# A change to a kernel

A Trainium2 kernel in raw Bass. Each change is traced through the code before it is run; then its result is given, and at the end why.

## The inputs

From the reference program:

~~~python
kernel_name = 'mk_adaln_attn_ffn_d1_seqx_r4_14e385'
~~~

The reference program's inputs, by name, type and shape:

~~~text
x: float32 [4, 512, 512]
fside_BxSxS_0: float32 [4, 512, 512]
cond_512: float32 [4, 128]
L0_cond_w: float32 [512]
L0_cond_u: float32 [512]
L0_attn_w_qkv: float32 [1536, 512]
L0_attn_w_o: float32 [512, 512]
L0_cond2_w: float32 [512]
L0_cond2_u: float32 [512]
L0_ffn_w_gate: float32 [2048, 512]
L0_ffn_w_up: float32 [2048, 512]
L0_ffn_w_down: float32 [512, 2048]
~~~

## The kernel

This version passes the check below. Parts that the changes do not touch are left out, as marked.

~~~python
import math
from contextlib import ExitStack
import concourse.bass as bass
from concourse import mybir
P = 128
ALU = mybir.AluOpType
ACT = mybir.ActivationFunctionType
AX_X = mybir.AxisListType.X
F32 = mybir.dt.float32
F32R = mybir.dt.float32r
BF16 = mybir.dt.bfloat16
FP8 = mybir.dt.float8e4
# ... lines 13 to 24 left out
KEEP_BINADE = 1.0 - 2.0 ** -9
# ... lines 26 to 32 left out
def adaln_attention_ffn(nc, x, fside, cond, w1, u1, w2, u2, w_qkv, w_o, w_gate, w_up, w_down, out):
    B, _, CJ, T = x.shape
    C = CJ * P
    HD = 32
    GROUPS = C // P
    HG = P // HD
    TT = T // P
    F = w_gate.shape[2]
    FJ = F // P
    FC = FJ // 4
# ... lines 43 to 51 left out
    SCALE = HD ** -0.5
    nc.disable_value_cache = True
    with ExitStack() as ctx:
        def sb(name, shape, dt):
            return ctx.enter_context(nc.sbuf_tensor(name, shape, dt))
        def sem(name):
            return ctx.enter_context(nc.semaphore(name))
        wqkv = sb("wqkv", [P, CJ, 3 * C], F32)
        wo = sb("wo", [P, GROUPS, C], F32)
        gate_q = sb("gate_q", [P, CJ, F], BF16)
        up_q = sb("up_q", [P, CJ, F], BF16)
# ... lines 63 to 69 stand in the diff
        pick = sb("pick", [P, HG, P], BF16)
        pickf = sb("pickf", [P, HG], F32)
        tf = sb("tf", [P, B], F32)
        tf2 = sb("tf2", [P, B], F32)
        wu = sb("wu", [P, 4, CJ], F32)
        ew = sb("ew", [P, 2, CJ], F32)
        decay_all = sb("decay_all", [P, B, 2 * CJ], F32)
        omd2_all = sb("omd2_all", [P, B, 2 * CJ], F32)
# ... lines 78 to 84 left out
        ek = sb("ek", [P, T], F32)
        late_unit = 2 * CJ + 1
        ekv = sb("ekv", [P, T], F32)
        eu = sb("eu", [P, T], F32)
        fn = sb("fn", [P, T], F32)
        fd = sb("fd", [P, T], F32)
        num = sb("num", [P, T], F32)
        den = sb("den", [P, T], F32)
# ... lines 93 to 100 stand in the diff
        rsum = sb("rsum", [P, T], F32)
        negmax = sb("negmax", [P, 2, TT, HG], F32)
        negmax_hl = sb("negmax_hl", [P, 2, TT, 2, HG], BF16)
        maxrow = sb("maxrow", [P, 2, T], BF16)
        HT = HG * T
        region_at = (nc.sbuf_base + 31) // 32 * 32
        region = sb("region", [P, 4 * HT + HG * P_LEN], F32)
        def cut(at, n, dt, pattern=None, **sizes):
# ... lines 109 to 111 left out
        stacks = nc.alloc_sbuf_tensor_at("stacks", [P, 4, HG, T], F32R, offset=region_at)
# ... lines 113 to 137 left out
        pair_e = rows[:, 6, :].bitcast(BF16).rearrange("p (j t) -> p j t", j=2)
        size = rows[:, 0, :].bitcast(BF16).rearrange("p (j t) -> p j t", j=2)
        tile_e = rsum[:, :].bitcast(BF16)[:, 0:T]
        top2 = rows[:, 6, :].bitcast(BF16).rearrange("p (j t) -> p j t", j=2)
# ... lines 142 to 144 left out
        last_q = [spare[c // 2][:, 4 * T * (c % 2):4 * T * (c % 2) + 4 * T].rearrange("p (j t) -> p j t", j=4) for c in range(FC)]
        last_q16 = rows[:, 2:4, :].rearrange("p j t -> p (j t)").bitcast(BF16).rearrange("p (j t) -> p j t", j=4)
# ... lines 147 to 160 left out
        h_in = sem("h_in")
# ... lines 162 to 176 left out
        tanh_ready = sem("tanh_ready")
# ... lines 178 to 181 left out
        qk_high = sem("qk_high")
        qk_rest = sem("qk_rest")
        qk_low = sem("qk_low")
        stacked = [[sem(f"stacked{s}_{i}") for i in range(HG)] for s in range(2)]
# ... lines 186 to 188 left out
        raw_copied = sem("raw_copied")
# ... lines 190 to 206 left out
        iq_ready = sem("iq_ready")
        rounded_8 = sem("rounded_8")
# ... lines 209 to 223 left out
        def qk_banks(g):
            return (bank[6:8], bank[4:6], bank[6:8], bank[6:8])[g]
# ... lines 226 to 254 left out
            return bank[5 + 2 * (n % 2)][:, :].rearrange("p (i t) -> p i t", i=2)
        def stack(eng, b, g, first, last):
            s, at = g % 2, at_stack[g % 2]
            if b == 0 and g == 1:
                eng.wait_ge(quartered, 2 * WC + FC)
            eng.wait_ge(qk_low, b * LOWS + (2, 4, 5, 6)[g])
            for i in range(first, last):
# ... lines 262 to 271 stand in the diff
            sp.sem_inc(down_ready, 1)
            sources = [(w, c) for w in (w_gate, w_up) for c in range(WC)]
            for n, (w, c) in enumerate(sources):
                if n >= 4:
                    sp.wait_ge(quartered, n - 3)
                sp.dma_start(landing(n), w[:, :, 512 * c:512 * c + 512]).then_inc(chunk_in[n % 4], 16)
                if n == 0:
                    for j in range(2):
                        sp.dma_start(kt[:, j, :], fside[0, :, j, :]).then_inc(k_in[j], 16)
                if n == 2:
                    sp.dma_start(h[:, :, :], x[0]).then_inc(h_in, 16)
                if n == 3:
                    sp.dma_start(wqkv[:, :, :], w_qkv).then_inc(weights_in, 16)
                    sp.dma_start(wo[:, :, :], w_o).then_inc(weights_in, 16)
                    sp.dma_start(xt[:, :, :], x[0]).then_inc(x_in, 16)
            for c in range(FC):
                n = 2 * WC + c
                sp.wait_ge(quartered, n - 3)
                sp.dma_start(landing(n), w_down[:, 4 * c:4 * c + 4, :]).then_inc(chunk_in[n % 4], 16)
            def turn(b, more):
                sp.wait_ge(down_ready, 1 + b)
                stack(sp, b, 1, 0, 2)
                if b:
                    sp.wait_ge(stored, b * (16 * CJ))
                    sp.dma_start(xt[:, :, :], x[b]).then_inc(x_in, 16)
# ... lines 297 to 306 stand in the diff
                    if more:
                        sp.dma_start(out[b, :, j, :], xt[:, j, :]).then_inc(stored, 16)
                    else:
                        pair, mine = slice(2 * (j % 2), 2 * (j % 2) + 2), columns_of(j // 2)
                        sp.dma_start(out[b, :, pair, mine], xt[:, pair, mine]).then_inc(stored, 16)
            sp.wait_ge(setup, SETUP_STEPS)
            sp.wait_ge(quartered, 2 * WC + 2)
            stack(sp, 0, 0, 0, 2)
            for b in range(B):
                turn(b, b + 1 < B)
            sp.wait_ge(weights_in, 32)
            sp.wait_ge(stored, B * (16 * CJ))
        @block.gpsimd
        def _(pool):
# ... lines 321 to 329 left out
            nc.gpsimd.affine_select(out=ident[:, :], in_=ident[:, :], compare_op=ALU.not_equal, fill=1.0,
                                    base=0, pattern=[[-1, P]], channel_multiplier=1).then_inc(made, 1)
            nc.gpsimd.affine_select(out=hide_kq[:, :], in_=hide_kq[:, :], compare_op=ALU.is_ge, fill=MASKED,
                                    base=0, pattern=[[1, P]], channel_multiplier=-1).then_inc(made, 1)
            nc.gpsimd.affine_select(out=hide_qk[:, :], in_=hide_qk[:, :], compare_op=ALU.is_ge, fill=MASKED,
                                    base=0, pattern=[[-1, P]], channel_multiplier=1).then_inc(made, 1)
            nc.gpsimd.affine_select(out=pickf[:, :], in_=pickf[:, :], compare_op=ALU.not_equal, fill=1.0,
                                    base=0, pattern=[[-1, HG]], channel_multiplier=1).then_inc(made, 1)
            for i, r in enumerate((BLOCK // CJ, BLOCK // FJ)):
                nc.gpsimd.affine_select(out=members[i], in_=members[i], compare_op=ALU.is_ge, fill=0.0,
                                        base=0, pattern=[[1, P]], channel_multiplier=-r).then_inc(made, 1)
            pool.wait_ge(made, 14)
            for i, r in enumerate((BLOCK // CJ, BLOCK // FJ)):
                nc.gpsimd.affine_select(out=members[i], in_=members[i], compare_op=ALU.is_ge, fill=0.0,
                                        base=r - 1, pattern=[[-1, P]], channel_multiplier=r).then_inc(made, 1)
            nc.gpsimd.affine_select(out=pickf[:, :], in_=pickf[:, :], compare_op=ALU.not_equal, fill=1.0,
                                    base=-HG, pattern=[[-1, HG]], channel_multiplier=1).then_inc(made, 1)
            pool.wait_ge(setup, SETUP_STEPS)
            pool.wait_ge(quartered, 2 * WC + 2)
            stack(pool, 0, 0, 2, HG)
            for b in range(B):
                pool.wait_ge(down_ready, 1 + b)
                stack(pool, b, 1, 2, HG)
# ... lines 353 to 359 stand in the diff
            def table(n):
                nc.scalar.add_instruction(mybir.InstLoadActFuncSet(name=nc.get_next_instruction_name(), act_func_set_id=n))
            def magnitudes(n):
                act.wait_ge(chunk_in[n % 4], 16 * (n // 4) + 16)
                nc.scalar.activation(rounded(n), landing(n), ACT.Abs, scale=KEEP_BINADE).then_inc(mag_ready, 1)
            def cap_exp(b, u):
                if not live(b, u):
# ... lines 367 to 376 left out
                nc.scalar.activation(exp_tile(b, u), k, ACT.Relu, scale=-1.0, bias=EXP_CAP).then_inc(capped, 1)
                act.wait_ge(capped, U + 1)
                nc.scalar.activation(exp_tile(b, u), exp_tile(b, u), ACT.Exp, scale=-1.0, bias=EXP_CAP).then_inc(ek_ready, 1)
# ... lines 380 to 388 left out
            def weigh(b, u, f):
# ... lines 390 to 394 left out
                nc.scalar.activation(tile[:, 0:T - 1], tile[:, 0:T - 1], ACT.Copy,
                                     scale=omd2_all[:, batch_of(b, u), CJ * second + j:CJ * second + j + 1]).then_inc(weighted, 1)
# ... lines 397 to 415 left out
            def inverse(b, u):
# ... lines 417 to 420 left out
                nc.scalar.activation(rec[:, :], rec[:, :], ACT.Exp, scale=-1.0,
# ... lines 422 to 428 left out
            table(6)
# ... lines 430 to 432 left out
            nc.scalar.activation(ew[:, :, :], ew[:, :, :], ACT.Exp, scale=-1.0).then_inc(exp_w, 1)
            act.wait_ge(setup, 1)
            nc.scalar.activation(tf[:, :], tf[:, :], ACT.Exp, scale=-1.0).then_inc(exp_w, 1)
# ... lines 436 to 439 left out
            nc.scalar.activation(two_root_gain[:, :], half_ln_gain[:, :], ACT.Exp, scale=0.5).then_inc(exp_w, 1)
            act.wait_ge(exp_w, 5)
            nc.scalar.activation(half_ln_gain[:, :], half_ln_gain[:, :], ACT.Copy, scale=0.5).then_inc(exp_w, 1)
            def copy_values(b, tiles):
                for t in tiles:
                    act.wait_ge(v_ready, b * TT + VALUE_ORDER.index(t) + 1)
                    nc.scalar.activation(v_sb[:, t, :], value_bank(t)[:, :], ACT.Copy).then_inc(v_copied, 1)
            def high_parts(b, g):
                if b or g:
                    for head in stacked[(g - 1) % 2]:
                        act.wait_ge(head, b * (STACK_INC * GROUPS // 2) + STACK_INC * ((g + 1) // 2))
# ... lines 451 to 457 stand in the diff
                act.wait_ge(raw_copied, 2 * b + 2)
                for g in (2, 3):
                    nc.scalar.activation(high_rows[g - 2], raw_rows[g - 2], ACT.Copy).then_inc(qk_high, 1)
            def low_parts(b, g):
# ... lines 462 to 468 stand in the diff
            def copy_maxima(b, g):
                act.wait_ge(mt_ready, b * GROUPS + g + 1)
                if g >= 2:
                    act.wait_ge(st_ready, b * (GROUPS * UNITS) + (g - 1) * UNITS)
                nc.scalar.activation(maxrow[0:2 * HG, g % 2, :], bank[2][0:2 * HG, :], ACT.Copy).then_inc(mt_copied, 1)
            def exps(b, g, first, last):
                for n in range(first, last):
                    i, tiles = n // PER_HEAD, KEY_TILES[n % PER_HEAD]
                    columns = sum(CAUSAL[t] for t in tiles)
                    act.wait_ge(st_ready, b * (GROUPS * UNITS) + g * UNITS + n + 1)
                    nc.scalar.activation(probs[:, i, P_AT[tiles[0]]:P_AT[tiles[0]] + columns],
                                         bank[4 + n % 2][:, 0:columns], ACT.Exp,
                                         scale=SCALE).then_inc(p_ready, 1)
            def sizes(b, f):
# ... lines 483 to 488 left out
                nc.scalar.activation(size, inter[:, 2 * f:2 * f + 2, :], ACT.Abs, scale=KEEP_BINADE).then_inc(abs_ready, 1)
# ... lines 490 to 494 left out
            def part_sizes(b, n):
# ... lines 496 to 502 left out
                nc.scalar.activation(size[:, :, columns_of(part)], inter[:, 2 * f:2 * f + 2, columns_of(part)], ACT.Abs,
                                     scale=KEEP_BINADE).then_inc(abs_ready, 1)
            def widen(b, n):
                act.wait_ge(rounded_8, b * FC + n + 1)
                if n >= 2:
                    act.wait_ge(iq_ready, b * FC + n - 1)
                nc.scalar.activation(wide[n % 2], eighths[n % 2], ACT.Copy).then_inc(widened, 1)
            def sum_reciprocal(b, g):
                act.wait_ge(pv_ready, b * GROUPS + g + 1)
                nc.scalar.activation(rsum[:, :], bank[7][:, :], ACT.Ln).then_inc(rsum_ready, 1)
                act.wait_ge(rsum_ready, b * (2 * GROUPS) + 2 * g + 1)
                nc.scalar.activation(rsum[:, :], rsum[:, :], ACT.Exp, scale=-1.0).then_inc(rsum_ready, 1)
            def turn(b, more):
                high_parts(b, 1)
                low_parts(b, 1)
                load_k(b, 1)
# ... lines 519 to 529 stand in the diff
                load_k(b, 2)
                reciprocals(b, 2)
                own_exp(b, 3)
                exps(b, 0, 8, 12)
# ... lines 534 to 546 stand in the diff
                load_k(b, 3)
                floored(b, 3)
                exps(b, 1, 3, 4)
                logarithm(b, 3)
                exps(b, 1, 4, 5)
                inverse(b, 3)
                exps(b, 1, 5, 6)
                own_exp(b, 4)
                exps(b, 1, 6, 9)
                weigh(b, 4, 0)
# ... lines 557 to 565 stand in the diff
                logarithm(b, 4)
                inverse(b, 4)
                exps(b, 2, 2, 3)
                own_exp(b, 5)
                exps(b, 2, 3, 4)
                weigh(b, 5, 0)
                weigh(b, 5, 1)
                exps(b, 2, 4, 9)
                cap_exp(b, 6)
                exps(b, 2, 9, 12)
# ... lines 576 to 585 stand in the diff
                exps(b, 3, 6, 12)
                load_k(b, 6)
                reciprocals(b, 6)
                own_exp(b, 7)
                sum_reciprocal(b, 3)
                load_late_k(b)
                weigh(b, 7, 0)
                weigh(b, 7, 1)
# ... lines 594 to 598 left out
                table(18)
                for j in range(CJ):
                    at = (slice(j, j + 1), whole) if more else (slice(2 * (j % 2), 2 * (j % 2) + 2), columns_of(j // 2))
                    act.wait_ge(x2_ready, b * CJ + j + 1)
                    nc.scalar.activation(tanh2[:, at[0], at[1]], xt[:, at[0], at[1]], ACT.Tanh, scale=0.5).then_inc(tanh2_ready, 1)
                if more:
                    copy_values(b + 1, (2, 3))
# ... lines 606 to 632 left out
                if more:
                    table(6)
# ... lines 635 to 637 left out
                    for n in range(FC):
                        widen(b, n)
                    copy_raw(b + 1, 3)
            def block_scales(n):
                act.wait_ge(spread, n + 1)
                for out, factor in ((scale_b, 0.25), (top_b[n % 2], E2M1_MAX / 2), (bottom_b[n % 2], -E2M1_MAX / 2)):
                    nc.scalar.activation(out, bank[2][:, :], ACT.Copy, scale=factor).then_inc(scaled, 1)
            def block_copy(n):
                blocks = P // per_block(n)
                act.wait_ge(gathered, n + 1)
                nc.scalar.activation(block_rows[0:blocks, :], bank[1][0:blocks, :], ACT.Copy).then_inc(block_copied, 1)
            def whole_steps(n):
# ... lines 650 to 654 left out
                nc.scalar.activation(steps_w, low, ACT.Copy).then_inc(quartered, 1)
# ... lines 656 to 661 left out
            for n in range(2 * WC):
# ... lines 663 to 681 left out
                if n == 0:
                    table(0)
                    act.wait_ge(h_in, 16)
                    nc.scalar.activation(h[:, :, :], h[:, :, :], ACT.Tanh, scale=0.5).then_inc(tanh_ready, 1)
                    table(6)
            for n in range(2 * WC + 2, 2 * WC + FC):
# ... lines 688 to 691 left out
            copy_values(0, (2, 3))
            block_copy(2 * WC)
            block_scales(2 * WC)
            for n in range(2 * WC, 2 * WC + FC):
# ... lines 696 to 703 left out
            act.wait_ge(quartered, 2 * WC + FC)
# ... lines 705 to 714 left out
        def spread_top(ch, groups, mine=whole):
            step = 1
            top, moved = top_e[:, mine], moved_e[:, mine]
# ... lines 718 to 722 left out
        def act_scales(ch, groups, mine=whole):
            spread_top(ch, groups, mine)
            top = top_e[:, mine]
            ch.link(nc.vector.tensor_scalar(top, top, SMALLEST, LARGEST, ALU.max, ALU.min))
            nc.vector.tensor_scalar(scale_b[:, mine], top, 8.0, None, ALU.mult)
            ch.link(nc.vector.tensor_scalar(inv[:, mine].bitcast(U16), top.bitcast(U16), -1.0, float(250 << 7), ALU.mult, ALU.add))
        def round_acts(ch, src, dst, clamped=q16, mine=whole):
            carry()
            ch.link(nc.vector.tensor_tensor(q8[:, :, mine], src, over(inv[:, mine]), ALU.mult, saturate=False))
            carry()
            ch.link(nc.vector.tensor_scalar(clamped[:, :, mine], q8[:, :, mine], E2M3_MAX / 64, -E2M3_MAX / 64, ALU.min, ALU.max))
            return nc.vector.tensor_tensor(dst, clamped[:, :, mine], over(scale_b[:, mine]), ALU.mult)
        def top_magnitude(ch, n, first):
# ... lines 736 to 738 left out
            if first:
                last = nc.vector.tensor_tensor(top_e, pair_e[:, 0, :], pair_e[:, 1, :], ALU.max)
            else:
                ch.link(nc.vector.tensor_tensor(pair_e[:, 0, :], pair_e[:, 0, :], pair_e[:, 1, :], ALU.max))
                last = nc.vector.tensor_tensor(top_e, top_e, pair_e[:, 0, :], ALU.max)
            if n < 2 * WC or n == 2 * WC + FC - 1:
# ... lines 745 to 770 left out
        def _(dve):
# ... lines 772 to 775 left out
            nc.vector.tensor_scalar(less_ident[:, :], ident[:, :], -1.0, None, ALU.mult)
# ... lines 777 to 798 left out
            def forward(b, u, f):
                if not live(b, u):
                    return
                U = unit(b, u)[2]
                d = decay(b, u)
                if f == 0:
                    dve.wait_ge(ek_ready, U + 1)
                    if U:
                        dve.wait_ge(num_ready, U)
                    if b >= 0 and u == late_unit:
                        dve.wait_ge(k_in[u % 2], k_loaded(b, u))
                    nc.vector.tensor_tensor(ekv[:, :], exp_tile(b, u), kt[:, u % 2, :], ALU.mult).then_inc(ekv_ready, 1)
                    nc.vector.tensor_tensor_scan(fd[:, :], d.to_broadcast([P, T]), exp_tile(b, u), 0.0, ALU.mult, ALU.add).then_inc(fwd_ready, 1)
                else:
                    dve.wait_ge(ekv_ready, U + 1)
                    nc.vector.tensor_tensor_scan(fn[:, :], d.to_broadcast([P, T]), ekv[:, :], 0.0, ALU.mult, ALU.add).then_inc(fwd_ready, 1)
            def backward(b, u, f):
                if not live(b, u):
                    return
                second, j, U = unit(b, u)
                if U and f == 0:
                    dve.wait_ge(divided, U)
                    if U > CJ or U % (2 * CJ):
                        dve.wait_ge(h_ready, U // (2 * CJ) * CJ + min(U % (2 * CJ), CJ))
                tile, dst = ((fd, den), (fn, num))[f]
                dve.wait_ge(weighted, 2 * U + f + 1)
                dve.wait_ge(fwd_ready, 2 * U + f + 1)
                nc.vector.tensor_tensor_scan(dst[:, ::-1], decay(b, u).to_broadcast([P, T]), tile[:, ::-1],
                                             0.0, ALU.mult, ALU.add).then_inc(bwd_ready, 1)
            def add_own(b, u):
                if not live(b, u):
                    return
                U = unit(b, u)[2]
                dve.wait_ge(eu_ready, U + 1)
                nc.vector.scalar_tensor_tensor(ekv[:, :], eu[:, :], CAPPED_EXP, kt[:, u % 2, :], ALU.min, ALU.mult).then_inc(euv_ready, 1)
                dve.wait_ge(bwd_ready, 2 * U + 1)
                nc.vector.scalar_tensor_tensor(den[:, :], eu[:, :], CAPPED_EXP, den[:, :], ALU.min, ALU.add).then_inc(summed, 1)
                dve.wait_ge(euv_ready, U + 1)
                dve.wait_ge(bwd_ready, 2 * U + 2)
                nc.vector.tensor_tensor(num[:, :], num[:, :], ekv[:, :], ALU.add).then_inc(num_ready, 1)
            def finish(b, u):
# ... lines 840 to 852 left out
                if not second:
                    dve.wait_ge(tanh_ready, n + 1)
# ... lines 855 to 861 left out
            forward(-1, CJ, 0)
            for n in range(2 * WC):
# ... lines 864 to 867 left out
                if n == 0:
                    forward(-1, CJ, 1)
                if n + 1 < 2 * WC:
                    block_maxima(ch, n + 1)
                if n % 2 == 0:
                    backward(-1, u, 0)
                    backward(-1, u, 1)
                    add_own(-1, u)
                else:
                    forward(-1, u + 1, 0)
                    forward(-1, u + 1, 1)
# ... lines 879 to 881 left out
            for c in range(FC):
                top_magnitude(ch, first + c, c == 0)
                if c < 2:
                    backward(-1, 8, c)
                elif c == 2:
                    add_own(-1, 8)
            block_maxima(ch, first)
            finish(-1, 8)
            for k, c in enumerate(ROUNDING):
                sum_weights(ch, first + k, first, landing(first + c), rounded(first + c))
                if k == 0:
                    forward(-1, 9, 0)
                    forward(-1, 9, 1)
                else:
                    round_weights(ch, first + k - 1, first, rounded(first + ROUNDING[k - 1]))
            backward(-1, 9, 0)
            round_weights(ch, first + FC - 1, first, rounded(first + ROUNDING[-1]))
            wq_done.append(ch.n)
            def maxima(b, g, k):
                n = (b * GROUPS + g) * SLOTS + k
                t, heads = slot_tiles(k)
                at = 2 * (k % 2)
                w = P * (t + 1)
                dve.wait_ge(s_ready, n + 1)
                if g >= 2 and k == 0:
                    dve.wait_ge(mt_ready, b * GROUPS + g - 1)
                o = negmax[:, g % 2, t, heads[0]:heads[-1] + 1]
                if len(heads) == HG:
                    o = o.rearrange("p (b i) -> p b i", b=2)
                    scored = banks[:, at:at + 2, 0:2 * w].rearrange("p b (i w) -> p b i w", i=2)
                else:
                    scored = banks[:, at:at + 2, 0:w]
                nc.vector.tensor_reduce(o, scored, AX_X, ALU.max, negate=True).then_inc(max_taken, 1)
# ... lines 915 to 921 left out
            def late_lows(b):
                for g in (2, 3):
                    dve.wait_ge(qk_high, b * HIGHS + 3 + g)
                    nc.vector.tensor_tensor(raw_rows[g - 2].bitcast(F32R), raw_rows[g - 2], high_rows[g - 2].bitcast(F32),
                                            ALU.subtract).then_inc(qk_low, 1)
# ... lines 927 to 942 left out
            def round_8(b, n):
                if n == 0:
                    carry()
                nc.vector.tensor_tensor(eighths[n % 2], inter[:, 4 * ROUNDING[n]:4 * ROUNDING[n] + 4, :], over(inv[:, :]),
                                        ALU.mult, saturate=False).then_inc(rounded_8, 1)
            def clamp_and_scale(qc, b, n):
                dve.wait_ge(widened, b * FC + n + 1)
                qc.link(nc.vector.tensor_scalar(wide[n % 2], wide[n % 2], E2M3_MAX / 64, -E2M3_MAX / 64, ALU.min, ALU.max))
                nc.vector.tensor_tensor(inter_q[ROUNDING[n]], wide[n % 2], over(scale_b[:, :]), ALU.mult).then_inc(iq_ready, 1)
# ... lines 952 to 958 left out
            def part_top(b, n):
                part, f = n // (FJ // 2), n % (FJ // 2)
                at = b * (FJ // 2) + n
                mine = columns_of(part)
# ... lines 963 to 965 left out
                if f:
                    nc.vector.tensor_tensor(top2[:, :, mine], top2[:, :, mine], size[:, :, mine], ALU.max).then_inc(tops, 1)
                else:
                    nc.vector.tensor_copy(top2[:, :, mine], size[:, :, mine]).then_inc(tops, 1)
            def part_scales(qc, b, part):
                mine = columns_of(part)
                dve.wait_ge(tops, b * (FJ // 2) + (part + 1) * (FJ // 2))
                qc.link(nc.vector.tensor_tensor(top_e[:, mine], top2[:, 0, mine], top2[:, 1, mine], ALU.max))
                qc.link(nc.vector.tensor_scalar(top_e[:, mine].bitcast(U16), top_e[:, mine].bitcast(U16), 0x7F80, None, ALU.bitwise_and))
                act_scales(qc, BLOCK // FJ, mine)
            def part_round(qc, part, c):
                mine = columns_of(part)
                round_acts(qc, inter[:, 4 * c:4 * c + 4, mine], last_q[c][:, :, mine], last_q16, mine).then_inc(iq_ready, 1)
# ... lines 979 to 999 left out
            def part_inputs(qc, part):
                mine = columns_of(part)
                round_acts(qc, ratio2[:, :, mine], xq[:, :, mine], last_q16, mine).then_inc(xq_ready, 1)
            def last_ffn(qc, b):
# ... lines 1004 to 1026 left out
                for n in range(FC):
                    for f in (2 * n, 2 * n + 1):
                        part_product(b, steps + f)
                        if f:
                            part_top(b, steps + f - 1)
                    part_round(qc, 0, n)
                part_top(b, 2 * steps - 1)
                part_scales(qc, b, 1)
                part_round(qc, 1, 0)
                part_out(b, 0)
                for n in range(1, FC):
# ... lines 1038 to 1051 stand in the diff
                finish(b, 1)
                late_lows(b)
                maxima(b, 1, 0)
                backward(b, 2, 0)
                maxima(b, 1, 1)
                backward(b, 2, 1)
                maxima(b, 1, 2)
                add_own(b, 2)
                maxima(b, 1, 3)
                forward(b, 3, 0)
                maxima(b, 1, 4)
                forward(b, 3, 1)
                maxima(b, 1, 5)
                split_maxima(b, 1)
                finish(b, 2)
                backward(b, 3, 0)
                backward(b, 3, 1)
                maxima(b, 2, 0)
                add_own(b, 3)
                maxima(b, 2, 1)
                normalise(b, 0)
                forward(b, 4, 0)
                maxima(b, 2, 2)
                forward(b, 4, 1)
                finish(b, 3)
# ... lines 1077 to 1085 stand in the diff
                maxima(b, 3, 0)
# ... lines 1087 to 1101 stand in the diff
                backward(b, 6, 1)
                normalise(b, 2)
                add_own(b, 6)
                forward(b, 7, 0)
                forward(b, 7, 1)
                finish(b, 6)
                normalise(b, 3)
                backward(b, 7, 0)
                backward(b, 7, 1)
                add_own(b, 7)
# ... lines 1112 to 1120 left out
                if not more:
# ... lines 1122 to 1134 left out
                forward(b, 8, 0)
                forward(b, 8, 1)
                for f in range(FJ // 2):
# ... lines 1138 to 1145 left out
                    if f < 2:
                        backward(b, 8, f)
                    elif f == 2:
                        add_own(b, 8)
                    elif f < 5:
                        forward(b, 9, f - 3)
                raise_top(b, FJ // 2 - 1)
                dve.wait_ge(tops, (b + 1) * (FJ // 2))
                qc.link(nc.vector.tensor_tensor(top_e, top2[:, 0, :], top2[:, 1, :], ALU.max))
                qc.link(nc.vector.tensor_scalar(top_e.bitcast(U16), top_e.bitcast(U16), 0x7F80, None, ALU.bitwise_and))
                act_scales(qc, BLOCK // FJ)
                round_8(b, 0)
                for n in range(1, FC):
                    round_8(b, n)
                    clamp_and_scale(qc, b, n - 1)
                clamp_and_scale(qc, b, FC - 1)
# ... lines 1162 to 1167 stand in the diff
            for b in range(B):
                turn(b, b + 1 < B)
        @block.tensor
        def _(pe):
            def project_values(b, t, first=0, last=CJ):
                if first == 0:
                    if t >= 2:
                        pe.wait_ge(h_ready, b * CJ + CJ)
                    else:
                        pe.wait_ge(raw_copied, 2 * b + 2)
                for j in range(first, last):
                    mm = nc.tensor.matmul(value_bank(t)[:, :], h[:, j, P * t:P * t + P], wqkv[:, j, 2 * C:3 * C],
                                          start=(j == 0), stop=(j == CJ - 1), skip_group_check=True)
                if last == CJ:
                    mm.then_inc(v_ready, 1)
            def project_qk(b, g, s):
                for j in range(CJ):
                    mm = nc.tensor.matmul(qk_banks(g)[s][:, :], wqkv[:, j, C * s + P * g:C * s + P * g + P], h[:, j, :],
                                          start=(j == 0), stop=(j == CJ - 1))
# ... lines 1187 to 1193 stand in the diff
                t, heads = slot_tiles(k)
                at = 2 * (k % 2)
                w = P * (t + 1)
                if t == 0:
                    for i in heads:
                        pe.wait_ge(stacked[s][i], b * (STACK_INC * GROUPS // 2) + STACK_INC * (g // 2 + 1))
                if k == 1 and g:
                    pe.wait_ge(mt_copied, b * GROUPS + g)
                if k < 2 and g == 0:
                    pe.wait_ge(out_ready, 1 + b * CJ - 2 + 2 * k if b else 1)
                else:
                    pe.wait_ge(max_taken, n - 1)
                for i in heads:
                    o, c = (bank[at + i // 2], w * (i % 2)) if t < 2 else (bank[at + i % 2], 0)
                    nc.tensor.matmul(o[:, c:c + w], qs[s][:, i, P * t:P * t + P], ks[s][:, i, 0:w],
                                     start=(t >= 2 or i % 2 == 0), stop=False, skip_group_check=True)
                    if t >= 2:
                        mm = nc.tensor.matmul(o[:, P * t:w], identb[:, :], hide_qk[:, :],
                                              start=False, stop=True, skip_group_check=True)
                    elif i % 2:
                        pair = o[:, 0:2 * w].rearrange("p (i w) -> p i w", i=2)[:, :, P * t:w]
                        mm = nc.tensor.matmul(pair, identb[:, :], hide_qk[:, :].rearrange("p (o w) -> p o w", o=1).to_broadcast([P, 2, P]),
                                              start=False, stop=True, skip_group_check=True)
                mm.then_inc(s_ready, 1)
# ... lines 1218 to 1224 left out
            def scores_by_key(b, g, n):
                s, i, tiles = g % 2, n // PER_HEAD, KEY_TILES[n % PER_HEAD]
                if n == 0:
                    pe.wait_ge(mt_copied, b * GROUPS + g + 1)
                    if g == 0:
                        pe.wait_ge(qk_low, b * LOWS + 4)
# ... lines 1231 to 1288 left out
            def part_down(b, part, c):
                pe.wait_ge(iq_ready, b * FC + part * FC + c + 1)
                for f in range(4):
                    for j in range(CJ):
                        o = bank[2 * part + j // 2][:, HALF * (j % 2):HALF * (j % 2) + HALF]
                        mm = nc.tensor.matmul(o, down_q[:, 4 * c + f, P * j:P * j + P], last_q[c][:, f, columns_of(part)],
                                              start=(c == 0 and f == 0 and j % 2 == 0), stop=(c == FC - 1 and f == 3),
                                              skip_group_check=True)
                if c == FC - 1:
                    mm.then_inc(down_ready, 1)
            def last_ffn(b):
                steps = FJ // 2
                for n in range(steps):
                    part_gate_up(b, n)
                part_gate_up(b, steps)
                part_gate_up(b, steps + 1)
                for c in range(FC):
                    for f in range(2 * c + 2, min(2 * c + 4, steps)):
                        part_gate_up(b, steps + f)
                    part_down(b, 0, c)
# ... lines 1309 to 1326 stand in the diff
                    nxt = g + 1 < GROUPS
                    for n in range(UNITS):
                        scores_by_key(b, g, n)
                        k = SLOT_BEHIND[0 if g == 0 else 1].get(n)
                        if nxt and k is not None:
                            scores(b, g + 1, k)
                        if g == 0 and n == 7:
                            project_values(b, 1)
# ... lines 1335 to 1338 left out
                    if g + 2 < GROUPS:
                        scores(b, g + 2, 0)
                        scores(b, g + 2, 1)
                if not more:
# ... lines 1343 to 1355 left out
                if more:
                    for t in (2, 3):
                        project_values(b + 1, t)
                    for s in range(2):
                        project_qk(b + 1, 0, s)
                    for s in range(2):
                        leave_low(b + 1, 0, s)
                pe.wait_ge(xq_ready, b + 1)
                for f in range(FJ // 2):
                    if f == 1 and more:
                        pe.wait_ge(v_copied, b * TT + TT + 2)
                        pe.wait_ge(qk_low, b * LOWS + LOWS + 2)
# ... lines 1368 to 1373 left out
                                mm = nc.tensor.matmul(bank[4 * (f % 2) + o + i][:, :], w[:, j, at:at + P], xq[:, j, :],
                                                      start=(j == 0), stop=(j == CJ - 1))
                        mm.then_inc(done, 1)
                pe.wait_ge(silu_ready, (b + 1) * (FJ // 2))
                for s in range(2):
                    project_qk(b + 1, 1, s)
                pe.wait_ge(inter_ready, (b + 1) * (FJ // 2))
# ... lines 1381 to 1386 stand in the diff
                            mm = nc.tensor.matmul(bank[j][:, :], down_q[:, 4 * c + f, P * j:P * j + P], inter_q[c][:, f, :],
                                                  start=(n == 0 and f == 0), stop=(n == FC - 1 and f == 3))
                mm.then_inc(down_ready, 1)
            def turn_tops(n):
                pe.wait_ge(pair_top, n + 1)
                for q in range(T // P):
                    mm = nc.tensor.matmul(bank[0][:, P * q:P * q + P], top_e[:, P * q:P * q + P], identb[:, :],
# ... lines 1394 to 1443 left out
            for t in (2, 3):
                project_values(0, t)
# ... lines 1446 to 1448 left out
            for s in range(2):
                project_qk(0, 0, s)
            for s in range(2):
                leave_low(0, 0, s)
            pe.wait_ge(v_copied, 2)
            for s in range(2):
                project_qk(0, 1, s)
            pe.wait_ge(qk_low, 2)
            for s in range(2):
                project_qk(0, 3, s)
# ... lines 1459 to 1466 left out
STACK_INC = 4 * 16
def kernel(**inputs):
# ... lines 1469 to 1472 left out
    B, T, C = a["x"].shape
    F = a["L0_ffn_w_gate"].shape[0]
    J, FJ = C // P, F // P
# ... lines 1476 to 1500 left out
~~~

## The check

Each version is built for the chip and then run in the instruction-level simulator with its race detector on. The run must end, and the outputs must be finite and agree with the reference within bounds. A version can fail by a data race, a semaphore race, a deadlock, NaN or inf, wrong values, a read of memory that it has not written, or a refusal by the build. The simulator fills memory that was never written with NaN and refuses most reads of bytes that still belong to an earlier tile. The race detector takes semaphore waits and drains, with what follows from them, as order. Queue order serves between TensorE's matmuls and transposes, except in the row-tile case below; on another engine it does not order a compute instruction's write after an earlier compute instruction's read, whatever the distance. It also counts as data races, when nothing orders them, two engines on one PSUM bank and 32-partition quadrant, reads included; two matmuls from different row tiles of one tiling mode into one bank and quadrant; and two Pool instructions in which different Q7 cores both read or both write the same 16 partitions, the cores being counted from each operand's start partition. A wait on an engine's compute instruction covers its earlier compute instructions. Most reads of SBUF or PSUM bytes last written under another tensor's name are refused, padding included.

## Change 1, to the kernel above

~~~diff
--- before.py
+++ after.py
@@ -63,7 +63,7 @@
         down_q = sb("down_q", [P, FJ, C], BF16)
         ident = sb("ident", [P, P], F32)
         identb = sb("identb", [P, P], BF16)
-        less_ident = sb("less_ident", [P, P], F32)
+        less_ident = sb("less_ident", [P, P], F32R)
         hide_kq = sb("hide_kq", [P, P], BF16)
         hide_qk = sb("hide_qk", [P, P], BF16)
         ones = sb("ones", [P, HD], F32)
@@ -93,8 +93,9 @@
         rec = sb("rec", [P, T], F32)
         carrier = sb("carrier", [P, 1], F32)
         v_sb = sb("v_sb", [P, TT, C], F32)
+        rows_at = (nc.sbuf_base + 31) // 32 * 32
         rows = sb("rows", [P, 8, T], F32)
-        halves = rows[:, 2:6, :].bitcast(F32R)
+        rounded_rows = nc.alloc_sbuf_tensor_at("rounded_rows", [P, 4, T], F32R, offset=rows_at + 2 * T * 4)
         attn = [rows[:, n, :] for n in (0, 6, 1, 7)]
         raw_rows = [rows[:, n:n + 7:6, :] for n in range(2)]
         high_rows = [rows[:, 2 + n:6 + n:2, :].bitcast(F32R) for n in range(2)]
@@ -262,10 +263,11 @@
                 if g >= 2:
                     eng.wait_ge(st_ready, b * (GROUPS * UNITS) + (g - 2) * UNITS + PER_HEAD * (i + 1))
                 mine = slice(HD * i, HD * i + HD)
+                source, base = (rounded_rows.bitcast(F32), 2) if g < 2 else (rows, 0)
                 q_high, q_low, k_high, k_low = ((2, 3, 4, 5), (2, 3, 4, 5), (2, 0, 4, 6), (3, 1, 5, 7))[g]
                 for r, (q, k) in enumerate(((q_high, k_high), (q_high, k_low), (q_low, k_high), (q_low, k_low))):
                     eng.dma_start(stacks[HD * r:HD * r + HD, at:at + 2, i, :].bitcast(F32),
-                                  rows[mine, q:k + 1:k - q, :]).then_inc(stacked[s][i], 16)
+                                  source[mine, q - base:k - base + 1:k - q, :]).then_inc(stacked[s][i], 16)
         @block.sync
         def _(sp):
             sp.sem_inc(out_ready, 1)
@@ -297,10 +299,12 @@
                 stack(sp, b, 2, 0, 2)
                 if more:
                     sp.wait_ge(v_ready, b * TT + TT)
+                    for head in stacked[0]:
+                        sp.wait_ge(head, (b + 1) * (STACK_INC * GROUPS // 2))
                     sp.dma_start(h[:, :, :], x[b + 1]).then_inc(h_in, 16)
                 stack(sp, b, 3, 0, 2)
                 if more:
-                    sp.wait_ge(iq_ready, b * FC + 2)
+                    sp.wait_ge(rounded_8, b * FC + 2)
                     stack(sp, b + 1, 0, 0, 2)
                 for j in range(CJ):
                     sp.wait_ge(out_ready, 1 + b * CJ + j + 1)
@@ -353,7 +357,7 @@
                 stack(pool, b, 2, 2, HG)
                 stack(pool, b, 3, 2, HG)
                 if b + 1 < B:
-                    pool.wait_ge(iq_ready, b * FC + 2)
+                    pool.wait_ge(rounded_8, b * FC + 2)
                     stack(pool, b + 1, 0, 2, HG)
         @block.scalar
         def _(act):
@@ -451,7 +455,7 @@
                 qk_bank = qk_banks(g)
                 for s in range(2):
                     act.wait_ge(qk_ready, projected(b, g) + s + 1)
-                    nc.scalar.activation(halves[:, 2 * s, :], qk_bank[s][:, :], ACT.Copy).then_inc(qk_high, 1)
+                    nc.scalar.activation(rounded_rows[:, 2 * s, :], qk_bank[s][:, :], ACT.Copy).then_inc(qk_high, 1)
             def late_high_parts(b):
                 for head in stacked[1]:
                     act.wait_ge(head, b * (STACK_INC * GROUPS // 2) + STACK_INC)
@@ -462,7 +466,7 @@
                 qk_bank = qk_banks(g)
                 for s in range(2):
                     act.wait_ge(qk_rest, b * 4 + 2 * g + s + 1)
-                    nc.scalar.activation(halves[:, 2 * s + 1, :], qk_bank[s][:, :], ACT.Copy).then_inc(qk_low, 1)
+                    nc.scalar.activation(rounded_rows[:, 2 * s + 1, :], qk_bank[s][:, :], ACT.Copy).then_inc(qk_low, 1)
             def copy_raw(b, g):
                 act.wait_ge(qk_ready, projected(b, g) + 2)
                 nc.scalar.activation(raw_rows[g - 2], banks[:, 6:8, :], ACT.Copy).then_inc(raw_copied, 1)
@@ -519,11 +523,11 @@
                 reciprocals(b, 1)
                 own_exp(b, 2)
                 copy_raw(b, 2)
-                copy_maxima(b, 0)
                 late_high_parts(b)
-                copy_values(b, (0,))
                 weigh(b, 2, 0)
                 weigh(b, 2, 1)
+                copy_maxima(b, 0)
+                copy_values(b, (0,))
                 exps(b, 0, 0, 5)
                 cap_exp(b, 3)
                 exps(b, 0, 5, 8)
@@ -534,13 +538,7 @@
                 copy_values(b, (1,))
                 weigh(b, 3, 0)
                 weigh(b, 3, 1)
-                if more:
-                    table(0)
-                    act.wait_ge(h_in, b * 16 + 32)
-                    nc.scalar.activation(h[:, :, :], h[:, :, :], ACT.Tanh, scale=0.5).then_inc(tanh_ready, 1)
                 copy_maxima(b, 1)
-                if more:
-                    table(6)
                 cap_exp(b, 4)
                 sum_reciprocal(b, 0)
                 exps(b, 1, 0, 3)
@@ -557,9 +555,15 @@
                 weigh(b, 4, 1)
                 exps(b, 1, 9, 12)
                 cap_exp(b, 5)
+                if more:
+                    table(0)
+                    act.wait_ge(h_in, b * 16 + 32)
+                    nc.scalar.activation(h[:, :, :], h[:, :, :], ACT.Tanh, scale=0.5).then_inc(tanh_ready, 1)
                 copy_maxima(b, 2)
                 load_k(b, 4)
                 floored(b, 4)
+                if more:
+                    table(6)
                 exps(b, 2, 0, 1)
                 sum_reciprocal(b, 1)
                 exps(b, 2, 1, 2)
@@ -576,10 +580,11 @@
                 load_k(b, 5)
                 reciprocals(b, 5)
                 own_exp(b, 6)
+                copy_maxima(b, 3)
+                exps(b, 3, 0, 1)
                 weigh(b, 6, 0)
-                copy_maxima(b, 3)
                 weigh(b, 6, 1)
-                exps(b, 3, 0, 2)
+                exps(b, 3, 1, 2)
                 sum_reciprocal(b, 2)
                 exps(b, 3, 2, 6)
                 cap_exp(b, 7)
@@ -1038,14 +1043,22 @@
                     part_round(qc, 1, n)
                 part_out(b, 1)
             def turn(b, more):
-                maxima(b, 0, 0)
-                maxima(b, 0, 1)
-                backward(b, 1, 1)
-                add_own(b, 1)
-                maxima(b, 0, 2)
-                maxima(b, 0, 3)
-                forward(b, 2, 0)
-                forward(b, 2, 1)
+                if b:
+                    forward(b, 2, 0)
+                    maxima(b, 0, 0)
+                    maxima(b, 0, 1)
+                    forward(b, 2, 1)
+                    maxima(b, 0, 2)
+                    maxima(b, 0, 3)
+                else:
+                    maxima(b, 0, 0)
+                    maxima(b, 0, 1)
+                    backward(b, 1, 1)
+                    add_own(b, 1)
+                    maxima(b, 0, 2)
+                    maxima(b, 0, 3)
+                    forward(b, 2, 0)
+                    forward(b, 2, 1)
                 maxima(b, 0, 4)
                 maxima(b, 0, 5)
                 split_maxima(b, 0)
@@ -1077,9 +1090,9 @@
                 maxima(b, 2, 3)
                 backward(b, 4, 0)
                 maxima(b, 2, 4)
-                backward(b, 4, 1)
                 maxima(b, 2, 5)
                 split_maxima(b, 2)
+                backward(b, 4, 1)
                 add_own(b, 4)
                 forward(b, 5, 0)
                 forward(b, 5, 1)
@@ -1087,15 +1100,15 @@
                 normalise(b, 1)
                 maxima(b, 3, 1)
                 finish(b, 4)
+                maxima(b, 3, 2)
                 backward(b, 5, 0)
-                maxima(b, 3, 2)
+                maxima(b, 3, 3)
                 backward(b, 5, 1)
-                maxima(b, 3, 3)
                 add_own(b, 5)
                 maxima(b, 3, 4)
-                forward(b, 6, 0)
                 maxima(b, 3, 5)
                 split_maxima(b, 3)
+                forward(b, 6, 0)
                 forward(b, 6, 1)
                 finish(b, 5)
                 backward(b, 6, 0)
@@ -1162,6 +1175,8 @@
                 assert qc.n == QUANT_STEPS, qc.n
                 finish(b, 8)
                 backward(b, 9, 0)
+                backward(b, 9, 1)
+                add_own(b, 9)
                 for j in range(CJ):
                     dve.wait_ge(down_ready, b + 2)
                     nc.vector.tensor_tensor(xt[:, j, :], bank[j][:, :], xt[:, j, :], ALU.add).then_inc(out_ready, 1)
@@ -1187,7 +1202,7 @@
                 mm.then_inc(qk_ready, 1)
             def leave_low(b, g, s):
                 pe.wait_ge(qk_high, b * HIGHS + 2 * g + s + 1)
-                nc.tensor.matmul(qk_banks(g)[s][:, :], less_ident[:, :], rows[:, 2 + 2 * s, :],
+                nc.tensor.matmul(qk_banks(g)[s][:, :], less_ident[:, :], rounded_rows[:, 2 * s, :],
                                  start=False, stop=True, skip_group_check=True).then_inc(qk_rest, 1)
             def scores(b, g, k):
                 s, n = g % 2, (b * GROUPS + g) * SLOTS + k
@@ -1309,18 +1324,30 @@
                 for c in range(FC):
                     part_down(b, 1, c)
             def turn(b, more):
-                for s in range(2):
-                    leave_low(b, 1, s)
-                scores(b, 0, 0)
-                scores(b, 0, 1)
-                pe.wait_ge(raw_copied, 2 * b + 1)
-                project_qk(b, 2, 0)
-                scores(b, 0, 2)
-                scores(b, 0, 3)
-                project_qk(b, 2, 1)
-                scores(b, 0, 4)
-                scores(b, 0, 5)
-                project_values(b, 0, 0, 2)
+                if b:
+                    pe.wait_ge(raw_copied, 2 * b + 1)
+                    project_qk(b, 2, 0)
+                    scores(b, 0, 0)
+                    scores(b, 0, 1)
+                    project_qk(b, 2, 1)
+                    scores(b, 0, 2)
+                    scores(b, 0, 3)
+                    project_values(b, 0, 0, 2)
+                    scores(b, 0, 4)
+                    scores(b, 0, 5)
+                else:
+                    for s in range(2):
+                        leave_low(b, 1, s)
+                    scores(b, 0, 0)
+                    scores(b, 0, 1)
+                    pe.wait_ge(raw_copied, 2 * b + 1)
+                    project_qk(b, 2, 0)
+                    scores(b, 0, 2)
+                    scores(b, 0, 3)
+                    project_qk(b, 2, 1)
+                    scores(b, 0, 4)
+                    scores(b, 0, 5)
+                    project_values(b, 0, 0, 2)
                 transpose_maxima(b, 0)
                 project_values(b, 0, 2)
                 for g in range(GROUPS):
@@ -1381,6 +1408,9 @@
                 for s in range(2):
                     project_qk(b + 1, 3, s)
                 for n, c in enumerate(ROUNDING):
+                    if n == FC - 1:
+                        for s in range(2):
+                            leave_low(b + 1, 1, s)
                     pe.wait_ge(iq_ready, b * FC + n + 1)
                     for f in range(4):
                         for j in range(CJ):
~~~

### Trace

1. Hunks in order.
- H1: `less_ident` becomes F32R.
- H2: `halves` goes; new tensor `rounded_rows` [P,4,T] F32R aliases `rows[:, 2:6]`.
- H3: `stack` reads `rounded_rows` for g<2 and `rows` for g≥2.
- H4: SP waits on `stacked[0]` before the `h` load; `iq_ready` becomes `rounded_8` before `stack(b+1,0)`.
- H5: the same swap on Pool.
- H6, H7: `high_parts` and `low_parts` write `rounded_rows`.
- H8 to H11: ACT reorder of `copy_maxima`, `copy_values`, the Tanh of `h`, the tables and `exps(b,3,..)`.
- H12 to H14: DVE turn split on `b`; `backward`, `forward`, `maxima` reordered.
- H15: `backward(b,9,1)` and `add_own(b,9)` move to the end of the DVE turn.
- H16: `leave_low` reads `rounded_rows`.
- H17, H18: PE turn split on `b`; `leave_low(b+1,1,s)` moves into the down projection at `n == FC-1`.

2. H2, address. `rows_at` rounds `sbuf_base` up to 32, as `region_at` does, and the offset `2*T*4` is row 2. In H3, g<2 gives q in {2,3}, k in {4,5}. Pair (2,4) is `0:3:2`, (2,5) is `0:4:3`, (3,4) is `1:3:1`, (3,5) is `1:4:2`: two rows each, in bounds. The alias takes no new space.

3. Names on rows 2 to 5. Does any read find bytes last written under the other name?
- `high_parts` writes `rounded_rows` 0 and 2, read by `leave_low` under that name. `low_parts` writes 1 and 3. `stack` g<2 reads all four under that name.
- `late_high_parts` writes `high_rows` (rows 2,4 and 3,5) under `rows`. `late_lows` and `stack` g=2,3 read them under `rows`.
- `last_q16` (rows 2:4) is written by `round_acts` before its read.
- `tanh2`, `wide`, `eighths`, `inter`, `ratio2` are declared in left-out lines.

On the printed lines every read follows a write under its own name.

4. H1, H16, legality. `less_ident` is written whole by a DVE `tensor_scalar` into a tensor declared F32R. Both matmul operands are now F32R, and both have F32R producers. Mixing with an earlier fp32 group in one bank is a matter the Trainium skill does not say anything on. Numerically, −1 and 0 are exact, and the moving rows were already rounded at the ACT write, so the subtraction is unchanged.

5. H18 against ACT: is there a cycle? PE in turn b issues `leave_low(b+1,1,0)`, which waits `qk_high >= (b+1)*HIGHS+3`. That comes from `high_parts(b+1,1)`, the first call of ACT turn b+1, so ACT must finish turn b, ending with `widen(b,0..3)` and `copy_raw(b+1,3)`. `copy_raw` needs `project_qk(b+1,3,s)`, issued on PE before the ROUNDING loop. `high_parts(b+1,1)` waits on `stacked[0]` at `(b+1)*128+64`, that is on `stack(b+1,0)`. This needs `rounded_8` from DVE and `qk_low >= (b+1)*LOWS+2`, which PE itself already waited for at `f == 1`. None needs `down_ready`. On SP, `stack(sp,b+1,0)` precedes the `out_ready` waits. No cycle forms. Banks are `bank[4:6]`, while the down groups use `bank[j]`, j<CJ, which is 4 by the `(0, 6, 1, 7)` attn rows; the groups do not meet.

6. `low_parts(b+1,1)` can now run before `down_ready`. It writes rows 3 and 5 behind `high_parts(b+1,1)`'s wait on `stacked[0]`, which closes the DMA reads of those rows. It increments `qk_low` to 3 and 4 of the batch. `late_lows` waits `qk_high` behind `late_high_parts`, which waits on `stacked[1]`, so the increment order stays.

7. H17, b≥1. `project_qk(b,2,0)` writes bank 6 after `raw_copied >= 2b+1`, the copy of group 3. `project_values(b,0,0,2)` waits `raw_copied >= 2b+2`, from `copy_raw(b,2)`, which needs both `project_qk(b,2,s)`, now issued earlier. On ACT `copy_raw(b,2)` follows `reciprocals(b,1)` and `own_exp(b,2)`, fed by DVE work moved earlier (H15). `finish(b,1)` comes later on DVE, but `own_exp`'s waits are left out. For b=0 the passing order already had `copy_raw` there. `value_bank` is left out, so its bank against bank 4, read by `low_parts`, cannot be checked; `raw_copied` from ACT covers `low_parts` anyway, since it is earlier on that engine.

8. H15, H12. `backward(b,9,1)` waits `weighted >= 2U+2`. `backward(b,9,0)` already needed `weigh(b,9,0)` within turn b; the place of `weigh(b,9,1)` and `own_exp(b,9)` is left out. `den` and `num` are written after `finish(b,8)` through the `divided` wait in `backward(b,9,0)`. `forward(b,2,0)` waits `num_ready >= U`, given by `add_own(b-1,9)`. The last turn leaves by `if not more`, and b=0 keeps its own pair, so each unit gets one call.

9. H8. `late_high_parts` waits on `stacked[1]`, from `stack(b,1)`, which needs only `qk_low` and `down_ready`. `weigh(b,2,·)` needs `forward(b,2,·)`, ahead of `maxima(b,0,4)`. DVE `late_lows` needs `late_high_parts`, which no longer sits behind `copy_maxima`. All are satisfiable.

10. H4 first part, H9, H10. SP waits `stacked[0] >= (b+1)*128`: two stacks of 64 per batch, reached when group 2 lands. The next increments come from `stack(b+1,0)`; Pool's heads issue it behind `rounded_8`, far downstream of the `h` load through Tanh. The Tanh consumer waits `tanh_ready` in `finish`; the first unit of the next batch is 6, later than the new place. Between `table(0)` and `table(6)` lie Tanh, a Copy, `load_k` and `floored`, whose bodies are left out; `logarithm(b,4)` follows `table(6)`.

11. H13, H14, H11. `copy_maxima(b,2)` needs `split_maxima(b,2)`, now earlier. `weigh(b,6,0)` needs `forward(b,6,0)`, after `split_maxima(b,3)`, and `copy_maxima(b,3)` stands before it. `backward(b,5,0)` after `maxima(b,3,2)` needs `scores(b,3,2)`, behind `exps(b,2,..)`; ACT's `cap_exp(b,6)` sits before `exps(b,2,9,12)`, with its waits left out. No printed cycle appears.

12. H4, H5: the weakened wait. `stack(b+1,0)` writes `stacks` slot `at_stack[0]`, aliased on `region`. The old wait `iq_ready >= b*FC+2` means `clamp_and_scale(b,1)`, which follows `round_8(b,2)` on DVE. It covered: reads of `inter` chunks ROUNDING[0..2], ACT `widen(b,0)` and `widen(b,1)`, and the clamps. The new wait covers only `round_8(b,0)` and `round_8(b,1)`, the reads of chunks ROUNDING[0..1]. Size check: slot pair 0 holds 2·HG·T·4 = 32T bytes; a chunk of `inter` in fp32 is 4·T·4 = 16T bytes, so the pair spans exactly two chunks and four chunks fill all of `stacks`. The permutation ROUNDING and the count 2 fit a layout where those two chunks are rounded first, and `rounded_8 >= 2` is then their last read. The cuts of `region` are left out, so whether `eighths`, `wide` or `inter_q` lie there is not shown. No race follows from the printed lines.

13. Weighing. No certain fault was found. The riskiest new access is the DMA write of `stacks` in `stack(b+1,0)`, closed by `wait_ge(rounded_8, b * FC + 2)` as far as the printed reads show. Next come the F32R matmul and the aliased name, then deadlock through left-out waits. The forecast is a pass, with a data race as the likeliest alternative.

Verdict before the run: it passes the check (chance of passing: 62 in 100).

### Result

The version passed the check. It also gave the right result on a Trainium2 chip.

## Why change 1 passed

A near version read memory that it had not written, or went out of bounds:

~~~text
RuntimeError: Attempt to read data for sbuf tensor rows (id: 42) accessed memory that's potentially conflicting with
  - rounded_rows_49 (line 98, 
~~~

From that version to this one:

~~~diff
--- before.py
+++ after.py
@@ -97,5 +97,4 @@
         rows = sb("rows", [P, 8, T], F32)
         rounded_rows = nc.alloc_sbuf_tensor_at("rounded_rows", [P, 4, T], F32R, offset=rows_at + 2 * T * 4)
-        halves = rows[:, 2:6, :].bitcast(F32R)
         attn = [rows[:, n, :] for n in (0, 6, 1, 7)]
         raw_rows = [rows[:, n:n + 7:6, :] for n in range(2)]
@@ -265,8 +264,9 @@
                     eng.wait_ge(st_ready, b * (GROUPS * UNITS) + (g - 2) * UNITS + PER_HEAD * (i + 1))
                 mine = slice(HD * i, HD * i + HD)
+                source, base = (rounded_rows.bitcast(F32), 2) if g < 2 else (rows, 0)
                 q_high, q_low, k_high, k_low = ((2, 3, 4, 5), (2, 3, 4, 5), (2, 0, 4, 6), (3, 1, 5, 7))[g]
                 for r, (q, k) in enumerate(((q_high, k_high), (q_high, k_low), (q_low, k_high), (q_low, k_low))):
                     eng.dma_start(stacks[HD * r:HD * r + HD, at:at + 2, i, :].bitcast(F32),
-                                  rows[mine, q:k + 1:k - q, :]).then_inc(stacked[s][i], 16)
+                                  source[mine, q - base:k - base + 1:k - q, :]).then_inc(stacked[s][i], 16)
         @block.sync
         def _(sp):
@@ -467,5 +467,5 @@
                 for s in range(2):
                     act.wait_ge(qk_rest, b * 4 + 2 * g + s + 1)
-                    nc.scalar.activation(halves[:, 2 * s + 1, :], qk_bank[s][:, :], ACT.Copy).then_inc(qk_low, 1)
+                    nc.scalar.activation(rounded_rows[:, 2 * s + 1, :], qk_bank[s][:, :], ACT.Copy).then_inc(qk_low, 1)
             def copy_raw(b, g):
                 act.wait_ge(qk_ready, projected(b, g) + 2)
~~~

The deciding rule comes from the check's statement and the message, not from a skill page: most reads of bytes last written under another tensor's name are refused. `rounded_rows` covers rows 2 to 5 of `rows` under a second name, so each reader must use its last writer's name.

The near version wrote rows 2 and 4 as `rounded_rows[:, 2 * s, :]` in `high_parts`, while `stack` read `rows[mine, q:k + 1:k - q, :]`. For g=0 the first pair is (2,4), both written under the alias. That fits the message, a read of `rows` conflicting with `rounded_rows`. The reader is not named; it is likely this DMA. In the kernel before the change the same read was safe, because `halves` was a view of `rows`.

`source, base = (rounded_rows.bitcast(F32), 2) if g < 2 else (rows, 0)` closes it. That read also takes alias rows 1 and 3, so `low_parts` must write `rounded_rows[:, 2 * s + 1, :]`; without that the opposite refusal would be expected (not run). For g≥2, `late_high_parts` rewrites rows 2 to 5 through `high_rows`, under `rows`, before `stack` reads them.

Both names address the same bytes, so the refusal concerns naming; the near version's chip behaviour is not run.

The trace in hindsight. Step 3 decided it by matching writers and readers name by name; step 2's four slices recount correctly. Step 13 ranked this risk below the `rounded_8` wait.

Step 9, "needs only `qk_low` and `down_ready`", is false: for b=0, `stack(b,1)` also waits `quartered >= 2 * WC + FC`.

Step 10, "first unit of the next batch is 6", conflicts with `forward(-1, CJ, 0)`, which points to 4; `unit` is left out. The Tanh still precedes `floored(b, 4)`.

Step 12 guessed fp32 `inter` and the layout of `region`. Steps 7, 8, 10 and 11 rested on left-out waits. The run settles the F32R matmul's legality, the absence of deadlock, and that the detector finds no race behind `rounded_8`.

To carry over. When a change adds an `alloc_sbuf_tensor_at` alias over part of an existing tensor, list every reader of those bytes, DMA sources included, and check for each loop case that it uses the name of the last writer.
